# A change to a kernel

A Trainium2 kernel in Tile for eight cores. Each change is traced through the code before it is run; then its result is given, and at the end why.

## The inputs

From the reference program:

~~~python
kernel_name = 'mk_adaln_ffn_d1_seqx_r2_178a76'
~~~

The reference program's inputs, by name, type and shape, before any split over the cores:

~~~text
x: bfloat16 [2, 2048, 512]
cond_1024: bfloat16 [2, 512]
L0_cond_weight: bfloat16 [512, 512]
L0_ffn_gate_w: bfloat16 [2, 512]
L0_ffn_w1: bfloat16 [2, 512, 2048]
L0_ffn_b1: bfloat16 [2, 2048]
L0_ffn_w2: bfloat16 [2, 2048, 512]
L0_ffn_b2: bfloat16 [2, 512]
L0_ffn_sw1: bfloat16 [512, 2048]
L0_ffn_sb1: bfloat16 [2048]
L0_ffn_sw2: bfloat16 [2048, 512]
L0_ffn_sb2: bfloat16 [512]
~~~

## The kernel

This version passes the check below.

~~~python
import concourse.bass as bass
import concourse.tile as tile
from concourse import mybir
from concourse.libnrt import PhysicalAddress, get_dma_mask_from_physical, logical_to_physical_core_id
from concourse.masks import make_identity
BF = mybir.dt.bfloat16
F32 = mybir.dt.float32
F16 = mybir.dt.float16
I32 = mybir.dt.int32
U32 = mybir.dt.uint32
ACT = mybir.ActivationFunctionType
ALU = mybir.AluOpType
P = 128
D = 512
HID = 2048
NJ = HID // P
T = 512
def input_shard_spec():
    return {
        "x": ("core_a", ("core_b", "hbm"), None),
        "cond_1024": ("core_a", None),
    }
def kernel(tc, ins, outs):
    nc = tc.nc
    x_d = ins["x"].flatten_outer_dims() if hasattr(ins["x"], "flatten_outer_dims") else ins["x"]
    x_d = ins["x"][:, :, :].flatten_outer_dims()
    y_d = ins["cond_1024"]
    W_d = ins["L0_cond_weight"]
    gw_d = ins["L0_ffn_gate_w"]
    w1_d, b1_d = ins["L0_ffn_w1"], ins["L0_ffn_b1"]
    w2_d, b2_d = ins["L0_ffn_w2"], ins["L0_ffn_b2"]
    sw1_d, sb1_d = ins["L0_ffn_sw1"], ins["L0_ffn_sb1"]
    sw2_d, sb2_d = ins["L0_ffn_sw2"], ins["L0_ffn_sb2"]
    out_d = outs[0][:, :, :].flatten_outer_dims()
    xs_dram = nc.dram_tensor("xs_scratch", [T, D], BF)
    ys_dram = [nc.dram_tensor(f"ys_scratch{h}", [T, D // 2], BF) for h in range(2)]
    H = D // 2
    PE, DVE, AC, POOL = nc.tensor, nc.vector, nc.scalar, nc.gpsimd
    ET = mybir.EngineType
    sync_data = mybir.DependencyInfo(mybir.DependencyClass.Sync, mybir.DependencyReason.DATA)
    from contextlib import ExitStack
    with ExitStack() as ctx:
        cst = ctx.enter_context(tc.tile_pool(name="cst", bufs=1))
        wp = ctx.enter_context(tc.tile_pool(name="wp", bufs=1))
        hp = ctx.enter_context(tc.tile_pool(name="hp", bufs=1))
        mid = ctx.enter_context(tc.tile_pool(name="mid", bufs=1))
        ps = ctx.enter_context(tc.tile_pool(name="ps", bufs=5, space=bass.MemoryType.PSUM))
        pt = ctx.enter_context(tc.tile_pool(name="pt", bufs=2, space=bass.MemoryType.PSUM))
        pm = ctx.enter_context(tc.tile_pool(name="pm", bufs=1, space=bass.MemoryType.PSUM))
        def mm():
            return ps.tile([P, 512], F32, name="mm")
        def tpt():
            return pt.tile([P, 512], BF, name="tp")
        def small():
            return pm.tile([P, 512], F32, name="small")
        def rev(ap):
            (pst, pn), (st_, n) = ap.ap
            return bass.AP(ap.tensor, ap.offset + (n - 1) * st_, [[pst, pn], [-st_, n]])
        order = tc.manual_schedule(engines={ET.PE, ET.Activation, ET.DVE, ET.SP})
        order.__enter__()
        warm = cst.tile([P, 512], BF, name="warm")
        DVE.memset(warm[:], 0.0)
        eps = cst.tile([P, 1], F32, name="eps")
        DVE.memset(eps[:], 1e-8)
        ident = cst.tile([P, P], BF, name="ident")
        make_identity(nc, ident[:])
        yst = cst.tile([4, P], BF, name="yst")
        st = cst.tile([68, P], BF, name="st")
        x_sb = mid.tile([P, 4, D], BF, name="x_sb")
        W_sb = mid.tile([P, 4, D], BF, name="W_sb")
        AC.dma_start(out=yst[:], in_=y_d[:, :].rearrange("a (c p) -> (a c) p", p=P))
        Wv = W_d[:, :].rearrange("(c p) d -> p c d", p=P)
        AC.dma_start(out=W_sb[:, 1, :], in_=Wv[:, 1, :])
        pre = cst.tile([P, 1], F32, name="pre")
        AC.activation(pre[:], eps[:], ACT.Sqrt)
        AC.dma_start(out=st[0:8, :], in_=gw_d[:, :].rearrange("e (c p) -> (e c) p", p=P))
        xv = x_d.rearrange("(c p) d -> p c d", p=P)
        for h, i0, i1 in ((0, 0, 1), (1, 2, 4)):
            nc.sync.dma_start(out=x_sb[:, :, h * H:(h + 1) * H], in_=xv[:, :, h * H:(h + 1) * H])
            nc.sync.dma_start(out=W_sb[:, i0:i1, :], in_=Wv[:, i0:i1, :])
        nc.sync.dma_start(out=st[8:24, :], in_=sb1_d[:].rearrange("(c p) -> c p", p=P))
        wt = {n: wp.tile([P, 8192], BF, name=n) for n in ("sw1", "w1a", "w1b", "w2a", "w2b", "sw2")}
        v1 = {n: wt[n][:].rearrange("p (k h) -> p k h", k=4) for n in ("sw1", "w1a", "w1b")}
        v2 = {n: wt[n][:].rearrange("p (j d) -> p j d", j=NJ) for n in ("w2a", "w2b", "sw2")}
        src1 = {"sw1": sw1_d[:, :], "w1a": w1_d[0, :, :], "w1b": w1_d[1, :, :]}
        src2 = {"sw2": sw2_d[:, :], "w2a": w2_d[0, :, :], "w2b": w2_d[1, :, :]}
        def load1(n, q, nq):
            w = HID // nq
            return nc.sync.dma_start(
                out=v1[n][:, :, q * w:(q + 1) * w],
                in_=src1[n].rearrange("(k p) h -> p k h", p=P)[:, :, q * w:(q + 1) * w])
        def load2(n, q, nq):
            w = NJ // nq
            nc.sync.dma_start(
                out=v2[n][:, q * w:(q + 1) * w, :],
                in_=src2[n].rearrange("(j p) d -> p j d", p=P)[:, q * w:(q + 1) * w, :])
        for q in range(4):
            load1("sw1", q, 4)
        load1("w1a", 0, 2)
        load1("w1b", 0, 2)
        load1("w1a", 2, 4)
        ones = cst.tile([P, P], BF, name="ones")
        POOL.memset(ones[:], 1.0)
        onef = cst.tile([P, 1], F32, name="onef")
        POOL.memset(onef[:], 1.0)
        tri = cst.tile([P, P], BF, name="tri")
        POOL.memset(tri[:], 1.0)
        POOL.affine_select(out=tri[:], in_=tri[:], pattern=[[1, P]], compare_op=ALU.is_gt,
                           fill=0.0, base=0, channel_multiplier=-1)
        tok = cst.tile([P, 4], F32, name="tok")
        POOL.iota(tok[:], pattern=[[P, 4]], base=0, channel_multiplier=1,
                  allow_small_or_imprecise_dtypes=True)
        rtok = cst.tile([P, 4], F32, name="rtok")
        POOL.tensor_scalar(rtok[:], tok[:], -1.0, float(T - 1), ALU.mult, ALU.add)
        POOL.dma_start(out=st[24:56, :], in_=b1_d[:, :].rearrange("e (c p) -> (e c) p", p=P))
        POOL.dma_start(out=st[56:64, :], in_=b2_d[:, :].rearrange("e (c p) -> (e c) p", p=P))
        POOL.dma_start(out=st[64:68, :], in_=sb2_d[:].rearrange("(c p) -> c p", p=P))
        hr = [hp.tile([P, NJ, T], BF, name=f"h{e}") for e in range(2)]
        POOL.memset(hr[0][:, 0, :], 0.0)
        wps = small()
        def warmup(n, w):
            for _ in range(n):
                PE.matmul(wps[:, 0:w], lhsT=warm[:, 0:P], rhs=warm[:, 0:w], start=True, stop=True)
        warmup(5, 512)
        tps = tpt()
        PE.transpose(tps[:, 0:4], yst[:], ident[0:4, 0:4])
        ycol = cst.tile([P, 4], F32, name="ycol")
        DVE.tensor_scalar(ycol[:], tps[:, 0:4], float(D) ** -0.5, None, ALU.mult)
        ysq = cst.tile([P, 4], BF, name="ysq")
        DVE.tensor_tensor(ysq[:], ycol[:], ycol[:], ALU.mult)
        xT = mid.tile([P, 4, T], BF, name="xT", tag="s4d")
        W2 = mid.tile([P, 4, D], BF, name="W2", tag="s4b")
        Wp = mid.tile([P, 4, D], BF, name="Wp", tag="s4c")
        xcT = mid.tile([P, 4, T], BF, name="xcT")
        dcol = cst.tile([P, 4], F32, name="dcol")
        def x_cols(i, eng):
            tp = tpt()
            for c in range(4):
                PE.transpose(tp[:, c * P:(c + 1) * P], x_sb[:, c, i * P:(i + 1) * P], ident[:])
            if eng is DVE:
                DVE.tensor_copy(xT[:, i, :], tp[:])
            else:
                AC.copy(xT[:, i, :], tp[:])
        def w_scaled(i, sq):
            DVE.tensor_scalar(Wp[:, i, :], W_sb[:, i, :], ycol[:, i:i + 1], None, ALU.mult)
            if sq is AC:
                AC.square(W2[:, i, :], W_sb[:, i, :])
            else:
                sq.tensor_tensor(W2[:, i, :], W_sb[:, i, :], W_sb[:, i, :], ALU.mult)
        accs = [mm() for _ in range(4)]
        def xc(oc, i):
            PE.matmul(accs[oc][:], lhsT=Wp[:, i, oc * P:(oc + 1) * P], rhs=xT[:, i, :],
                      start=(i == 0), stop=(i == 3))
        w_scaled(0, POOL)
        x_cols(0, DVE)
        x_cols(1, AC)
        warmup(1, 128)
        w_scaled(1, AC)
        xc(0, 0)
        xc(1, 0)
        x_cols(2, DVE)
        x_cols(3, AC)
        w_scaled(2, AC)
        w_scaled(3, DVE)
        xc(2, 0)
        xc(3, 0)
        for oc in range(4):
            xc(oc, 1)
        tps2 = tpt()
        PE.transpose(tps2[:, 0:68], st[:], ident[0:68, 0:68])
        bcol = cst.tile([P, 68], F32, name="bcol")
        DVE.tensor_copy(bcol[:], tps2[:, 0:68])
        dg = cst.tile([P, 4], F32, name="dg")
        DVE.tensor_tensor(dg[:], bcol[:, 4:8], bcol[:, 0:4], ALU.subtract)
        dps = small()
        for o in range(4):
            for i in range(4):
                PE.matmul(dps[:, o:o + 1], lhsT=W2[:, i, o * P:(o + 1) * P], rhs=ysq[:, i:i + 1],
                          start=(i == 0), stop=(i == 3))
        AC.activation(dcol[:], dps[:, 0:4], ACT.Sqrt, bias=eps[:])
        DVE.reciprocal(dcol[:], dcol[:])
        DVE.tensor_tensor(dg[:], dg[:], dcol[:], ALU.mult)
        dgs = cst.tile([P, 2, 4], BF, name="dgs")
        DVE.tensor_copy(dgs[:, 0, :], dg[:])
        DVE.tensor_tensor(dgs[:, 1, :], dg[:], dgs[:, 0, :], ALU.subtract)
        for oc in range(4):
            for i in (2, 3):
                xc(oc, i)
            if oc % 2 == 0:
                AC.activation(xcT[:, oc, :], accs[oc][:], ACT.Copy, scale=dcol[:, oc:oc + 1])
            else:
                DVE.tensor_scalar(xcT[:, oc, :], accs[oc][:], dcol[:, oc:oc + 1], None, ALU.mult)
        drp = mm()
        for oc in range(4):
            for m in range(2):
                PE.matmul(drp[:, oc * P:(oc + 1) * P], lhsT=dgs[:, m, oc:oc + 1].to_broadcast([P, P]), rhs=ident[:],
                          start=(m == 0), stop=(m == 1))
        hs = hp.tile([P, NJ, T], BF, name="hs")
        def g1s(js, between=None):
            for j in js:
                acc = mm()
                for k in range(4):
                    if k == 1 and between:
                        between()
                    PE.matmul(acc[:], lhsT=v1["sw1"][:, k, j * P:(j + 1) * P], rhs=xcT[:, k, :],
                              start=(k == 0), stop=(k == 3))
                AC.activation(hs[:, j, :], acc[:], ACT.Relu, bias=bcol[:, 8 + j:9 + j])
        vcol = cst.tile([P, 4], F32, name="vcol")
        junk = mid.tile([P, 4, D], BF, name="junk", tag="s4e")
        for i in range(4):
            DVE.scalar_tensor_tensor(junk[:, i, :], W_sb[:, i, :], ycol[:, i:i + 1], drp[:], ALU.mult, ALU.mult,
                                     accum_out=vcol[:, i:i + 1])
        vs = cst.tile([P, 4, 2], BF, name="vs")
        DVE.tensor_copy(vs[:, :, 0], vcol[:])
        DVE.tensor_tensor(vs[:, :, 1], vcol[:], vs[:, :, 0], ALU.subtract)
        xtok = mid.tile([P, 4, D], BF, name="xtok", tag="s4a")
        def to_rows(c):
            tp = tpt()
            for o in range(4):
                PE.transpose(tp[:, o * P:(o + 1) * P], xcT[:, o, c * P:(c + 1) * P], ident[:])
            AC.copy(xtok[:, c, :], tp[:])
        g1s((0, 1))
        to_rows(0)
        g1s((2,))
        to_rows(1)
        to_rows(2)
        scp = small()
        for c in range(4):
            for i in range(4):
                PE.matmul(scp[:, 2 * c:2 * c + 2], lhsT=xT[:, i, c * P:(c + 1) * P], rhs=vs[:, i, :],
                          start=(i == 0), stop=(i == 3))
        score = cst.tile([P, 4], F32, name="score")
        DVE.tensor_reduce(score[:], scp[:, 0:8].rearrange("p (c s) -> p c s", s=2),
                          mybir.AxisListType.X, ALU.add)
        selb = cst.tile([P, 5], BF, name="selb")
        POOL.memset(selb[:, 4:5], 0.0)
        DVE.tensor_scalar(selb[:, 0:4], score[:], 0.0, None, ALU.is_gt)
        t1 = cst.tile([P, 4], F32, name="t1")
        DVE.tensor_tensor(t1[:], selb[:, 0:4], rtok[:], ALU.mult)
        DVE.tensor_tensor(t1[:], t1[:], tok[:], ALU.add)
        g1s((3,))
        cup = small()
        PE.matmul(cup[:, 0:5], lhsT=tri[:], rhs=selb[:], start=True, stop=False)
        for c in range(4):
            PE.matmul(cup[:, c + 1:5], lhsT=ones[:], rhs=selb[:, c:c + 1].to_broadcast([P, 4 - c]),
                      start=False, stop=(c == 3))
        to_rows(3)
        posi = cst.tile([P, 4], I32, name="posi")
        DVE.tensor_tensor(posi[:], t1[:], cup[:, 0:4], ALU.subtract)
        cntf = cst.tile([P, 2], F32, name="cntf")
        DVE.tensor_copy(cntf[:, 1:2], cup[:, 4:5])
        DVE.tensor_scalar(cntf[:, 0:1], cup[:, 4:5], -1.0, float(T), ALU.mult, ALU.add)
        cnt = cst.tile([P, 3], I32, name="cnt")
        DVE.tensor_scalar(cnt[:, 0:2], cntf[:], 1.0, None, ALU.max)
        wide = cst.tile([P, 1], F32, name="wide")
        DVE.tensor_scalar(wide[:], cntf[:, 0:1], 0.5, float(T), ALU.is_lt, ALU.mult)
        DVE.tensor_tensor(cnt[:, 2:3], wide[:], cntf[:, 0:1], ALU.add)
        scat = []
        for c in range(4):
            w_ = POOL.indirect_dma_start(
                out=xs_dram[:, :], out_offset=bass.IndirectOffsetOnAxis(ap=posi[:, c:c + 1].bitcast(U32), axis=0),
                in_=xtok[:, c, :], in_offset=None).ins
            for o_ in scat:
                tc.declare_no_dep(w_, o_, reason="the slots of two tokens differ")
            scat.append(w_)
        none = cst.tile([P, 2], F32, name="none")
        POOL.tensor_scalar(none[:], cntf[:], 0.5, None, ALU.is_lt)
        off = cst.tile([P, 2], F32, name="off")
        POOL.tensor_scalar(off[:], none[:], -1e30, None, ALU.mult)
        b1e = cst.tile([P, 2, NJ], F32, name="b1e")
        for e in range(2):
            last_b = POOL.tensor_scalar(b1e[:, e, :], bcol[:, 24 + 16 * e:40 + 16 * e], off[:, e:e + 1], None, ALU.add).ins
        kb = cst.tile([P, 4], F32, name="kb")
        POOL.tensor_tensor(kb[:], bcol[:, 56:60], bcol[:, 60:64], ALU.add)
        POOL.tensor_tensor(kb[:], kb[:], bcol[:, 64:68], ALU.add)
        tc.add_manual_dep(load1("w1a", 3, 4).ins, last_b.name, sync_data, reason="after the scatters are issued")
        xso = mid.tile([P, 4, D], BF, name="xso", tag="s4b")
        for h in range(2):
            rl = nc.sync.dma_start(out=xso[:, :, h * H:(h + 1) * H],
                                   in_=xs_dram[:, :].rearrange("(c p) d -> p c d", p=P)[:, :, h * H:(h + 1) * H]).ins
            for w_ in scat:
                tc.add_manual_dep(rl, w_.name, sync_data, reason="every scatter fills some slots")
        load2("w2a", 0, 2)
        load2("w2b", 0, 2)
        load1("w1b", 1, 2)
        load2("w2a", 1, 2)
        load2("w2b", 1, 2)
        for q in range(2):
            load2("sw2", q, 2)
        g1s(range(4, 7))
        nreg = [PE.value_load(cnt[0:1, e:e + 1], min_val=1, max_val=T) for e in range(2)]
        srs = [PE.shape_register(e) for e in range(2)]
        PE.move_shape([srs[0]], [[(1, nreg[0])]])
        PE.move_shape([srs[1]], [[(-1, nreg[1])]])
        areg = [AC.value_load(cnt[0:1, e:e + 1], min_val=1, max_val=T) for e in range(2)]
        asr = [AC.shape_register(e) for e in range(2)]
        AC.move_shape([asr[0]], [[(1, areg[0])]])
        AC.move_shape([asr[1]], [[(-1, areg[1])]])
        dreg = DVE.value_load(cnt[0:1, 1:2], min_val=1, max_val=T)
        dsr = DVE.shape_register(0)
        DVE.move_shape([dsr], [[(-1, dreg)]])
        def pe_(e, ap):
            return (ap if e == 0 else rev(ap)).shape_from_register(srs[e])
        def a_(e, ap):
            return (ap if e == 0 else rev(ap)).shape_from_register(asr[e])
        def d_(ap):
            return rev(ap).shape_from_register(dsr)
        g1s(range(7, 10))
        wreg = PE.value_load(cnt[0:1, 2:3], min_val=1, max_val=T)
        wsr = PE.shape_register(2)
        PE.move_shape([wsr], [[(1, wreg)]])
        g1s(range(10, 13))
        xsT = mid.tile([P, 4, T], BF, name="xsT")
        def to_cols(o):
            tp = tpt()
            for b in range(4):
                PE.transpose(tp[:, b * P:(b + 1) * P], xso[:, b, o * P:(o + 1) * P], ident[:])
            if o != 1:
                DVE.tensor_copy(xsT[:, o, :], tp[:])
            else:
                AC.copy(xsT[:, o, :], tp[:])
        to_cols(0)
        to_cols(1)
        g1s((13,))
        to_cols(2)
        to_cols(3)
        rb = cst.tile([P, 32], F32, name="rb")
        DVE.tensor_scalar(rb[:], bcol[:, 24:56], 0.0, None, ALU.max)
        nneg = cst.tile([P, 1], F32, name="nneg")
        DVE.tensor_scalar(nneg[:], none[:, 1:2], -1.0, None, ALU.mult)
        cacc = [mid.tile([P, D], F32, name=f"cacc{e}") for e in range(2)]
        for j in range(NJ):
            for e in range(2):
                wv = v2["w2a" if e == 0 else "w2b"]
                if True:
                    r_ = rb[:, 16 * e + j:16 * e + j + 1]
                    if j == 0:
                        DVE.tensor_scalar(cacc[e][:], wv[:, 0, :], r_, None, ALU.mult)
                    else:
                        DVE.scalar_tensor_tensor(cacc[e][:], wv[:, j, :], r_, cacc[e][:], ALU.mult, ALU.add)
        csp = mid.tile([P, 2, D], BF, name="csp", tag="s4b")
        for e in range(2):
            DVE.tensor_copy(csp[:, e, :], cacc[e][:])
        for j in range(NJ):
            pair = [mm(), mm()]
            for ks in ((0, 1), (2, 3)) if j == 0 else ((0, 1, 2, 3),):
                for e in range(2):
                    wv = v1["w1a" if e == 0 else "w1b"]
                    for k in ks:
                        PE.matmul(pe_(e, pair[e][:]), lhsT=wv[:, k, j * P:(j + 1) * P], rhs=pe_(e, xsT[:, k, :]),
                                  start=(k == 0), stop=(k == 3))
            for e in range(2):
                AC.activation(a_(e, hr[e][:, j, :]), a_(e, pair[e][:]), ACT.Relu, bias=b1e[:, e, j:j + 1])
        ysb_ = mid.tile([P, 2, 2, T], BF, name="ysb", tag="s4e")
        yso_ = mid.tile([P, 2, 4, H], BF, name="yso", tag="s4c")
        yr_ = mid.tile([P, 2, 4, H], BF, name="yr", tag="s4d")
        ysb, yso, yr = ([t_[:, h] for h in range(2)] for t_ in (ysb_, yso_, yr_))
        z = mid.tile([P, 8, H], F32, name="z")
        ke = cst.tile([P, 8], F32, name="ke")
        def expert_constants():
            cep = small()
            for e in range(2):
                for o in range(4):
                    PE.matmul(cep[:, 4 * e + o:4 * e + o + 1], lhsT=csp[:, e, o * P:(o + 1) * P],
                              rhs=ones[:, 0:1], start=True, stop=True)
            kc = cst.tile([P, 8], F32, name="kc")
            DVE.tensor_tensor(kc[:, 0:4], cep[:, 4:8], kb[:], ALU.add)
            DVE.tensor_tensor(kc[:, 4:8], cep[:, 0:4], kb[:], ALU.add)
            kd = cst.tile([P, 4], F32, name="kd")
            DVE.tensor_tensor(kd[:], kc[:, 4:8], kc[:, 0:4], ALU.subtract)
            DVE.scalar_tensor_tensor(ke[:, 0:4], kd[:], none[:, 0:1], kc[:, 0:4], ALU.mult, ALU.add)
            DVE.scalar_tensor_tensor(ke[:, 4:8], kd[:], nneg[:], kc[:, 4:8], ALU.mult, ALU.add)
        yacc = [None] * 4
        def g2r(dc, js):
            if js[0] == 0:
                yacc[dc] = mm()
            acc = yacc[dc]
            for j in js:
                for e in range(2):
                    wv = v2["w2a" if e == 0 else "w2b"]
                    lhsT = wv[:, j, dc * P:(dc + 1) * P]
                    if j == 0 and e == 0:
                        PE.matmul(acc[:].shape_from_register(wsr), lhsT=lhsT,
                                  rhs=hr[0][:, 0, :].shape_from_register(wsr), start=True, stop=False)
                    else:
                        PE.matmul(pe_(e, acc[:]), lhsT=lhsT, rhs=pe_(e, hr[e][:, j, :]),
                                  start=False, stop=(j == NJ - 1 and e == 1))
        def y_out(dc):
            h, q = dc // 2, dc % 2
            AC.activation(a_(0, ysb[h][:, q, :]), a_(0, yacc[dc][:]), ACT.Identity, bias=ke[:, dc:dc + 1])
            DVE.tensor_scalar(d_(ysb[h][:, q, :]), d_(yacc[dc][:]), ke[:, 4 + dc:5 + dc], None, ALU.add)
        def y_rows(h):
            for b2_ in range(2):
                tp = tpt()
                for b in range(2):
                    for q in range(2):
                        PE.transpose(tp[:, b * H + q * P:b * H + (q + 1) * P],
                                     ysb[h][:, q, (2 * b2_ + b) * P:(2 * b2_ + b + 1) * P], ident[:])
                dst = yso[h][:, 2 * b2_:2 * b2_ + 2, :].rearrange("p b d -> p (b d)")
                if b2_ == 0:
                    DVE.tensor_copy(dst, tp[:])
                else:
                    AC.copy(dst, tp[:])
            nc.sync.dma_start(out=ys_dram[h][:, :].rearrange("(c p) d -> p c d", p=P), in_=yso[h])
            for c in range(4):
                POOL.indirect_dma_start(
                    out=yr[h][:, c, :], out_offset=None, in_=ys_dram[h][:, :],
                    in_offset=bass.IndirectOffsetOnAxis(ap=posi[:, c:c + 1].bitcast(U32), axis=0))
        g2r(0, range(NJ))
        g2r(1, range(NJ))
        g2r(2, range(11))
        expert_constants()
        g2r(2, range(11, NJ))
        y_out(0)
        y_out(1)
        g2r(3, range(4))
        y_out(2)
        y_rows(0)
        g2r(3, range(4, NJ))
        y_out(3)
        g1s((14,))
        g1s((15,), lambda: y_rows(1))
        rcv = [wp.tile([P, 4, 8, H], BF, name=f"rcv{h}", tag=("w1a", "w1b")[h]) for h in range(2)]
        recv = [rcv[q // 4][:, q % 4] for q in range(8)]
        osb = mid.tile([P, 8, H], BF, name="osb", tag="s4a")
        parts = [(q, q % 4, q // 4 * H, q // 4 * H + H) for q in range(6)]
        parts += [(q, q % 4, lo, lo + P) for q in (6, 7) for lo in (H, H + P)]
        for q, c, lo, hi in parts:
            w, f = hi - lo, lo % H
            acc = mm()
            for j in range(NJ):
                PE.matmul(acc[:, 0:w], lhsT=hs[:, j, c * P:(c + 1) * P], rhs=v2["sw2"][:, j, lo:hi],
                          start=(j == 0), stop=(j == NJ - 1))
            DVE.tensor_tensor(z[:, q, f:f + w], x_sb[:, c, lo:hi], yr[lo // H][:, c, f:f + w], ALU.add)
            DVE.tensor_tensor(osb[:, q, f:f + w], acc[:, 0:w], z[:, q, f:f + w], ALU.add)
        order.__exit__(None, None, None)
        ov = out_d.rearrange("(r c p) d -> c p r d", r=8, p=P)
        far = range(4, 8)
        with tc.collective(replica_groups=[list(range(8))], shared_outs=[r[:] for r in rcv], sems=9) as cc:
            for arm in tc.SwitchCoreId([ET.Pool, ET.SP], n=256):
                rank = arm.logical % 8
                phys = [logical_to_physical_core_id(arm.logical - rank + r, arm.node_id_4 & 1, trn_type="TRN2")
                        for r in range(8)]
                masks = [get_dma_mask_from_physical(ph, phys[0]) for ph in phys]
                if rank == 0:
                    inc = [bin(m).count("1") for m in masks]
                    cc.wait_entry_barrier(synchronizes=[r[:] for r in rcv])
                    for q in range(7):
                        cc.wait_inc(cc.sems[q], (2 if q == 6 else 1) * sum(inc[1:]), acquire=[recv[q]])
                    cc.wait_inc(cc.sems[7], 2 * sum(inc[1:4]), acquire=[recv[7][:, 1:4]])
                    cc.wait_inc(cc.sems[8], 2 * sum(inc[4:8]), acquire=[recv[7][:, 4:8]])
                    writes = []
                    for q in range(8):
                        c, lo = q % 4, q // 4 * H
                        sets = [(ov[c][:, r0:r1, lo:lo + H], recv[q][:, r0:r1, :])
                                for r0, r1 in ([(1, 8)] if q < 7 else [(1, 4), (4, 8)])]
                        sets.insert(0, (ov[c][:, 0, lo:lo + H], osb[:, q, :]))
                        for o_ap, i_ap in sets:
                            w_ = nc.sync.dma_start(out=o_ap, in_=i_ap).ins
                            for o_ in writes:
                                tc.declare_no_dep(w_, o_, reason="disjoint rows or columns of out")
                            writes.append(w_)
                else:
                    pa = PhysicalAddress.from_phys(phys[0])
                    for q, c, lo, hi in parts:
                        w, f = hi - lo, lo % H
                        sem = cc.sems[8 if q == 7 and rank in far else q]
                        cc.remote_dma(recv[q][:, rank, f:f + w], osb[:, q, f:f + w], remote_sem=sem,
                                      pid=pa.pnc, routing_id=pa.rid, dma_engine_mask=masks[rank])
~~~

## The check

Each version is built for the chip and then run in the instruction-level simulator with its race detector on. The run must end, and the outputs must be finite and agree with the reference within bounds. A version can fail by a data race, a semaphore race, a deadlock, NaN or inf, wrong values, a read of memory that it has not written, or a refusal by the build. The simulator fills memory that was never written with NaN and refuses most reads of bytes that still belong to an earlier tile. Tile gives a tile its slot at its first write; tiles of one tag take their slots in the order in which the code first writes them, while other ready work may be reordered; a deadlock over slots is found when the kernel is built.

## Change 1, to the kernel above

~~~diff
--- before.py
+++ after.py
@@ -7,7 +7,7 @@
 F32 = mybir.dt.float32
 F16 = mybir.dt.float16
 I32 = mybir.dt.int32
-U32 = mybir.dt.uint32
+U16 = mybir.dt.uint16
 ACT = mybir.ActivationFunctionType
 ALU = mybir.AluOpType
 P = 128
@@ -32,8 +32,6 @@
     sw1_d, sb1_d = ins["L0_ffn_sw1"], ins["L0_ffn_sb1"]
     sw2_d, sb2_d = ins["L0_ffn_sw2"], ins["L0_ffn_sb2"]
     out_d = outs[0][:, :, :].flatten_outer_dims()
-    xs_dram = nc.dram_tensor("xs_scratch", [T, D], BF)
-    ys_dram = [nc.dram_tensor(f"ys_scratch{h}", [T, D // 2], BF) for h in range(2)]
     H = D // 2
     PE, DVE, AC, POOL = nc.tensor, nc.vector, nc.scalar, nc.gpsimd
     ET = mybir.EngineType
@@ -98,7 +96,14 @@
             load1("sw1", q, 4)
         load1("w1a", 0, 2)
         load1("w1b", 0, 2)
-        load1("w1a", 2, 4)
+        load1("w1a", 1, 2)
+        load1("w1b", 1, 2)
+        load2("w2a", 0, 2)
+        load2("w2b", 0, 2)
+        load2("w2a", 1, 2)
+        load2("w2b", 1, 2)
+        for q in range(2):
+            load2("sw2", q, 2)
         ones = cst.tile([P, P], BF, name="ones")
         POOL.memset(ones[:], 1.0)
         onef = cst.tile([P, 1], F32, name="onef")
@@ -112,6 +117,26 @@
                   allow_small_or_imprecise_dtypes=True)
         rtok = cst.tile([P, 4], F32, name="rtok")
         POOL.tensor_scalar(rtok[:], tok[:], -1.0, float(T - 1), ALU.mult, ALU.add)
+        NI = T + 4
+        low16 = cst.tile([P, 16], I32, name="low16")
+        POOL.iota(low16[:], pattern=[[1, 16]], base=0, channel_multiplier=0)
+        wcol = cst.tile([P, 32], I32, name="wcol")
+        POOL.iota(wcol[:], pattern=[[1, 32]], base=0, channel_multiplier=0)
+        tokh = cst.tile([P, 4], F16, name="tokh")
+        POOL.tensor_copy(tokh[:], tok[:])
+        pmod = cst.tile([P, 16], I32, name="pmod")
+        POOL.iota(pmod[:], pattern=[[0, 16]], base=0, channel_multiplier=1)
+        selp = cst.tile([P, 16], F16, name="selp")
+        grp = cst.tile([P, 8], F16, name="grp")
+        POOL.memset(grp[:], 1.0)
+        POOL.affine_select(out=grp[:], in_=grp[:], pattern=[[-16, 8]], compare_op=ALU.is_ge,
+                           fill=0.0, base=0, channel_multiplier=1)
+        POOL.affine_select(out=grp[:], in_=grp[:], pattern=[[16, 8]], compare_op=ALU.is_ge,
+                           fill=0.0, base=15, channel_multiplier=-1)
+        idx_s = cst.tile([P, 33], U16, name="idx_s")
+        idx_t = cst.tile([P, 33], U16, name="idx_t")
+        POOL.memset(idx_s[:, 32:33], 0)
+        POOL.memset(idx_t[:, 32:33], 0)
         POOL.dma_start(out=st[24:56, :], in_=b1_d[:, :].rearrange("e (c p) -> (e c) p", p=P))
         POOL.dma_start(out=st[56:64, :], in_=b2_d[:, :].rearrange("e (c p) -> (e c) p", p=P))
         POOL.dma_start(out=st[64:68, :], in_=sb2_d[:].rearrange("(c p) -> c p", p=P))
@@ -122,6 +147,8 @@
             for _ in range(n):
                 PE.matmul(wps[:, 0:w], lhsT=warm[:, 0:P], rhs=warm[:, 0:w], start=True, stop=True)
         warmup(5, 512)
+        DVE.tensor_scalar(pmod[:], pmod[:], 15, None, ALU.bitwise_and)
+        DVE.tensor_tensor(selp[:], pmod[:], low16[:], ALU.is_equal)
         tps = tpt()
         PE.transpose(tps[:, 0:4], yst[:], ident[0:4, 0:4])
         ycol = cst.tile([P, 4], F32, name="ycol")
@@ -213,17 +240,8 @@
         vs = cst.tile([P, 4, 2], BF, name="vs")
         DVE.tensor_copy(vs[:, :, 0], vcol[:])
         DVE.tensor_tensor(vs[:, :, 1], vcol[:], vs[:, :, 0], ALU.subtract)
-        xtok = mid.tile([P, 4, D], BF, name="xtok", tag="s4a")
-        def to_rows(c):
-            tp = tpt()
-            for o in range(4):
-                PE.transpose(tp[:, o * P:(o + 1) * P], xcT[:, o, c * P:(c + 1) * P], ident[:])
-            AC.copy(xtok[:, c, :], tp[:])
         g1s((0, 1))
-        to_rows(0)
         g1s((2,))
-        to_rows(1)
-        to_rows(2)
         scp = small()
         for c in range(4):
             for i in range(4):
@@ -244,9 +262,18 @@
         for c in range(4):
             PE.matmul(cup[:, c + 1:5], lhsT=ones[:], rhs=selb[:, c:c + 1].to_broadcast([P, 4 - c]),
                       start=False, stop=(c == 3))
-        to_rows(3)
         posi = cst.tile([P, 4], I32, name="posi")
         DVE.tensor_tensor(posi[:], t1[:], cup[:, 0:4], ALU.subtract)
+        pq = cst.tile([P, 2, 4], I32, name="pq")
+        DVE.tensor_scalar(pq[:, 0, :], posi[:], 15, None, ALU.bitwise_and)
+        DVE.tensor_scalar(pq[:, 1, :], posi[:], 4, None, ALU.logical_shift_right)
+        oh_m = cst.tile([P, 4, 16], F16, name="oh_m")
+        DVE.tensor_tensor(oh_m[:], low16[:].unsqueeze(1).to_broadcast([P, 4, 16]),
+                          pq[:, 0, :].unsqueeze(2).to_broadcast([P, 4, 16]), ALU.is_equal)
+        oh_w = cst.tile([P, 4, 32], F16, name="oh_w")
+        DVE.tensor_tensor(oh_w[:], wcol[:].unsqueeze(1).to_broadcast([P, 4, 32]),
+                          pq[:, 1, :].unsqueeze(2).to_broadcast([P, 4, 32]), ALU.is_equal)
+        DVE.tensor_tensor(oh_w[:], oh_w[:], tokh[:].unsqueeze(2).to_broadcast([P, 4, 32]), ALU.mult)
         cntf = cst.tile([P, 2], F32, name="cntf")
         DVE.tensor_copy(cntf[:, 1:2], cup[:, 4:5])
         DVE.tensor_scalar(cntf[:, 0:1], cup[:, 4:5], -1.0, float(T), ALU.mult, ALU.add)
@@ -255,39 +282,34 @@
         wide = cst.tile([P, 1], F32, name="wide")
         DVE.tensor_scalar(wide[:], cntf[:, 0:1], 0.5, float(T), ALU.is_lt, ALU.mult)
         DVE.tensor_tensor(cnt[:, 2:3], wide[:], cntf[:, 0:1], ALU.add)
-        scat = []
+        g1s((4,))
+        ixp = small()
         for c in range(4):
-            w_ = POOL.indirect_dma_start(
-                out=xs_dram[:, :], out_offset=bass.IndirectOffsetOnAxis(ap=posi[:, c:c + 1].bitcast(U32), axis=0),
-                in_=xtok[:, c, :], in_offset=None).ins
-            for o_ in scat:
-                tc.declare_no_dep(w_, o_, reason="the slots of two tokens differ")
-            scat.append(w_)
+            PE.matmul(ixp[:, 0:32], lhsT=oh_m[:, c, :].unsqueeze(1).to_broadcast([P, 8, 16]), rhs=oh_w[:, c, :],
+                      start=(c == 0), stop=(c == 3))
+        DVE.tensor_copy(idx_s[:, 0:32], ixp[:, 0:32])
+        xsT = mid.tile([P, 4, NI], BF, name="xsT")
+        for k in range(4):
+            POOL.indirect_copy(xsT[:, k, :], xcT[:, k, :], idx_s[:], i_know_this_is_slow=True)
+        slw = cst.tile([P, 4, 8], F16, name="slw")
+        DVE.tensor_tensor(slw[:], posi[:].unsqueeze(2).to_broadcast([P, 4, 8]),
+                          grp[:].unsqueeze(1).to_broadcast([P, 4, 8]), ALU.mult)
         none = cst.tile([P, 2], F32, name="none")
         POOL.tensor_scalar(none[:], cntf[:], 0.5, None, ALU.is_lt)
         off = cst.tile([P, 2], F32, name="off")
         POOL.tensor_scalar(off[:], none[:], -1e30, None, ALU.mult)
         b1e = cst.tile([P, 2, NJ], F32, name="b1e")
         for e in range(2):
-            last_b = POOL.tensor_scalar(b1e[:, e, :], bcol[:, 24 + 16 * e:40 + 16 * e], off[:, e:e + 1], None, ALU.add).ins
+            POOL.tensor_scalar(b1e[:, e, :], bcol[:, 24 + 16 * e:40 + 16 * e], off[:, e:e + 1], None, ALU.add)
         kb = cst.tile([P, 4], F32, name="kb")
         POOL.tensor_tensor(kb[:], bcol[:, 56:60], bcol[:, 60:64], ALU.add)
         POOL.tensor_tensor(kb[:], kb[:], bcol[:, 64:68], ALU.add)
-        tc.add_manual_dep(load1("w1a", 3, 4).ins, last_b.name, sync_data, reason="after the scatters are issued")
-        xso = mid.tile([P, 4, D], BF, name="xso", tag="s4b")
-        for h in range(2):
-            rl = nc.sync.dma_start(out=xso[:, :, h * H:(h + 1) * H],
-                                   in_=xs_dram[:, :].rearrange("(c p) d -> p c d", p=P)[:, :, h * H:(h + 1) * H]).ins
-            for w_ in scat:
-                tc.add_manual_dep(rl, w_.name, sync_data, reason="every scatter fills some slots")
-        load2("w2a", 0, 2)
-        load2("w2b", 0, 2)
-        load1("w1b", 1, 2)
-        load2("w2a", 1, 2)
-        load2("w2b", 1, 2)
-        for q in range(2):
-            load2("sw2", q, 2)
-        g1s(range(4, 7))
+        g1s((5,))
+        iyp = small()
+        PE.matmul(iyp[:, 0:32], lhsT=selp[:].unsqueeze(1).to_broadcast([P, 8, 16]),
+                  rhs=slw[:].rearrange("p c g -> p (c g)"), start=True, stop=True)
+        DVE.tensor_copy(idx_t[:, 0:32], iyp[:, 0:32])
+        g1s((6,))
         nreg = [PE.value_load(cnt[0:1, e:e + 1], min_val=1, max_val=T) for e in range(2)]
         srs = [PE.shape_register(e) for e in range(2)]
         PE.move_shape([srs[0]], [[(1, nreg[0])]])
@@ -309,21 +331,7 @@
         wreg = PE.value_load(cnt[0:1, 2:3], min_val=1, max_val=T)
         wsr = PE.shape_register(2)
         PE.move_shape([wsr], [[(1, wreg)]])
-        g1s(range(10, 13))
-        xsT = mid.tile([P, 4, T], BF, name="xsT")
-        def to_cols(o):
-            tp = tpt()
-            for b in range(4):
-                PE.transpose(tp[:, b * P:(b + 1) * P], xso[:, b, o * P:(o + 1) * P], ident[:])
-            if o != 1:
-                DVE.tensor_copy(xsT[:, o, :], tp[:])
-            else:
-                AC.copy(xsT[:, o, :], tp[:])
-        to_cols(0)
-        to_cols(1)
-        g1s((13,))
-        to_cols(2)
-        to_cols(3)
+        g1s(range(10, 16))
         rb = cst.tile([P, 32], F32, name="rb")
         DVE.tensor_scalar(rb[:], bcol[:, 24:56], 0.0, None, ALU.max)
         nneg = cst.tile([P, 1], F32, name="nneg")
@@ -347,15 +355,12 @@
                 for e in range(2):
                     wv = v1["w1a" if e == 0 else "w1b"]
                     for k in ks:
-                        PE.matmul(pe_(e, pair[e][:]), lhsT=wv[:, k, j * P:(j + 1) * P], rhs=pe_(e, xsT[:, k, :]),
+                        PE.matmul(pe_(e, pair[e][:]), lhsT=wv[:, k, j * P:(j + 1) * P], rhs=pe_(e, xsT[:, k, 0:T]),
                                   start=(k == 0), stop=(k == 3))
             for e in range(2):
                 AC.activation(a_(e, hr[e][:, j, :]), a_(e, pair[e][:]), ACT.Relu, bias=b1e[:, e, j:j + 1])
-        ysb_ = mid.tile([P, 2, 2, T], BF, name="ysb", tag="s4e")
-        yso_ = mid.tile([P, 2, 4, H], BF, name="yso", tag="s4c")
-        yr_ = mid.tile([P, 2, 4, H], BF, name="yr", tag="s4d")
-        ysb, yso, yr = ([t_[:, h] for h in range(2)] for t_ in (ysb_, yso_, yr_))
-        z = mid.tile([P, 8, H], F32, name="z")
+        ysb = mid.tile([P, 4, T], BF, name="ysb", tag="s4e")
+        yT = mid.tile([P, 4, NI], BF, name="yT")
         ke = cst.tile([P, 8], F32, name="ke")
         def expert_constants():
             cep = small()
@@ -386,26 +391,9 @@
                         PE.matmul(pe_(e, acc[:]), lhsT=lhsT, rhs=pe_(e, hr[e][:, j, :]),
                                   start=False, stop=(j == NJ - 1 and e == 1))
         def y_out(dc):
-            h, q = dc // 2, dc % 2
-            AC.activation(a_(0, ysb[h][:, q, :]), a_(0, yacc[dc][:]), ACT.Identity, bias=ke[:, dc:dc + 1])
-            DVE.tensor_scalar(d_(ysb[h][:, q, :]), d_(yacc[dc][:]), ke[:, 4 + dc:5 + dc], None, ALU.add)
-        def y_rows(h):
-            for b2_ in range(2):
-                tp = tpt()
-                for b in range(2):
-                    for q in range(2):
-                        PE.transpose(tp[:, b * H + q * P:b * H + (q + 1) * P],
-                                     ysb[h][:, q, (2 * b2_ + b) * P:(2 * b2_ + b + 1) * P], ident[:])
-                dst = yso[h][:, 2 * b2_:2 * b2_ + 2, :].rearrange("p b d -> p (b d)")
-                if b2_ == 0:
-                    DVE.tensor_copy(dst, tp[:])
-                else:
-                    AC.copy(dst, tp[:])
-            nc.sync.dma_start(out=ys_dram[h][:, :].rearrange("(c p) d -> p c d", p=P), in_=yso[h])
-            for c in range(4):
-                POOL.indirect_dma_start(
-                    out=yr[h][:, c, :], out_offset=None, in_=ys_dram[h][:, :],
-                    in_offset=bass.IndirectOffsetOnAxis(ap=posi[:, c:c + 1].bitcast(U32), axis=0))
+            AC.activation(a_(0, ysb[:, dc, :]), a_(0, yacc[dc][:]), ACT.Identity, bias=ke[:, dc:dc + 1])
+            DVE.tensor_scalar(d_(ysb[:, dc, :]), d_(yacc[dc][:]), ke[:, 4 + dc:5 + dc], None, ALU.add)
+            POOL.indirect_copy(yT[:, dc, :], ysb[:, dc, :], idx_t[:], i_know_this_is_slow=True)
         g2r(0, range(NJ))
         g2r(1, range(NJ))
         g2r(2, range(11))
@@ -415,11 +403,8 @@
         y_out(1)
         g2r(3, range(4))
         y_out(2)
-        y_rows(0)
         g2r(3, range(4, NJ))
         y_out(3)
-        g1s((14,))
-        g1s((15,), lambda: y_rows(1))
         rcv = [wp.tile([P, 4, 8, H], BF, name=f"rcv{h}", tag=("w1a", "w1b")[h]) for h in range(2)]
         recv = [rcv[q // 4][:, q % 4] for q in range(8)]
         osb = mid.tile([P, 8, H], BF, name="osb", tag="s4a")
@@ -431,8 +416,11 @@
             for j in range(NJ):
                 PE.matmul(acc[:, 0:w], lhsT=hs[:, j, c * P:(c + 1) * P], rhs=v2["sw2"][:, j, lo:hi],
                           start=(j == 0), stop=(j == NJ - 1))
-            DVE.tensor_tensor(z[:, q, f:f + w], x_sb[:, c, lo:hi], yr[lo // H][:, c, f:f + w], ALU.add)
-            DVE.tensor_tensor(osb[:, q, f:f + w], acc[:, 0:w], z[:, q, f:f + w], ALU.add)
+                if j == NJ - 2:
+                    for o in range(w // P):
+                        PE.matmul(acc[:, o * P:(o + 1) * P], lhsT=yT[:, lo // P + o, c * P:(c + 1) * P], rhs=ident[:],
+                                  start=False, stop=False)
+            DVE.tensor_tensor(osb[:, q, f:f + w], acc[:, 0:w], x_sb[:, c, lo:hi], ALU.add)
         order.__exit__(None, None, None)
         ov = out_d.rearrange("(r c p) d -> c p r d", r=8, p=P)
         far = range(4, 8)
~~~

### Trace

1. Hunks in order.
- `U32` becomes `U16`.
- The DRAM tensors `xs_dram` and `ys_dram` go.
- All `load1` and `load2` weight loads now sit together on the SP queue.
- New constants in `cst`: `low16`, `wcol`, `tokh`, `pmod`, `selp`, `grp`, `idx_s`, `idx_t`.
- Two DVE ops on `pmod`/`selp` follow the warmup.
- `xtok`/`to_rows` go.
- DVE gains `pq`, `oh_m`, `oh_w`.
- Scatters become PE matmuls into `ixp` (pool `pm`), then four `indirect_copy` into `xsT` of 516 columns.
- `slw` and `iyp` give `idx_t`.
- `xso`, its reloads and `to_cols` go; `g1s` is regrouped.
- `xsT` is read through `0:T`.
- `ysb` is reshaped; `yT` is new; `yso`, `yr`, `z`, `y_rows` go.
- `y_out` ends in an `indirect_copy`.
- The output loop adds `yT` into `acc` by identity matmuls, and one DVE add remains.

2. Removed names. `U32` was used only in the two `IndirectOffsetOnAxis` calls, both removed. `xtok`, `xso`, `z`, `yr`, `to_cols` and `y_rows` have no remaining reader. `last_b` lost its assignment along with its only use. `H` and `load1`/`load2` remain defined. The manual dependencies on `scat` ordered DRAM traffic that no longer exists, so nothing is left uncovered.

3. Weight loads. `load1("w1a", 0, 2)` covers columns 0..1023 and `load1("w1a", 1, 2)` covers 1024..2047; the old quarters 2 and 3 are replaced exactly. `w1b` has both halves, `w2a`, `w2b` and `sw2` both halves. Each `wt` tile has its own slot at that time, so no load waits for compute.

4. Is `idx_s` the inverse permutation? An unselected token has `t1` = tok, so `posi` = tok minus the selected count before it. A selected one has `t1` = 511, so `posi` = 511 minus that count. Slots 0..511 are therefore each hit once. `oh_m[p,c,m]` is 1 where `posi & 15` = m; `oh_w[p,c,w]` holds the token number where `posi >> 4` = w. The matmul over c = 0..3 gives `ixp[m, w]` = token of slot 16w + m%16, with one nonzero term. For token 5 unselected at slot 3, m = 3 and w = 0 receive 5. Slot 511 is m = 15, w = 31, inside 32 columns. `tok` reaches 511 and fp16 holds integers to 2048, so the product and the fp32 sum are exact. The copy to U16 is of whole non-negative values.

5. Index layout. The broadcast `[P, 8, 16]` makes output partition q carry m = q%16, so each group of 16 partitions holds the whole list, index i at partition i%16, column i//16. The Trainium skill gives GpSimd core k partitions 16k to 16k+15, which matches a per-core list. That `indirect_copy` consumes indices in this wrapped order is not printed; the construction is coherent with it in both directions. `NI` = 516 needs ceil(516/16) = 33 columns, and `idx_s`, `idx_t` have 33. Column 32 is set by `POOL.memset(idx_s[:, 32:33], 0)`, likewise for `idx_t`, so the four spare outputs take element 0 and no unwritten index is read. All indices are below 512, the row length of `xcT[:, k, :]` and `ysb[:, dc, :]`.

6. Is `idx_t` right? `grp[p,g]` keeps 1 where p - 16g >= 0 and 15 - p + 16g >= 0, so g = p//16. `slw[p,c,g]` is `posi` there. `iyp[m, 8c+g]` sums over p with p%16 = m%16 and p//16 = g: one partition, p = 16g + m. The token is 128c + p = 16(8c+g) + m, so column w = 8c+g is exactly the wrapped list. Last case c = 3, g = 7, m = 15: token 511, column 31. `selp` is finished by DVE from `pmod & 15` against `low16`, whose values come from two iotas with the right steps.

7. Operand legality. `bitwise_and` and `logical_shift_right` act on I32 in and I32 out with integer immediates. Comparisons produce 0 or 1 in F16 from I32 inputs below 2^24. All DVE pairs are full 128-partition tiles starting at partition 0, so the two-quadrant hang on the Trainium skill's VectorE page does not arise. The `indirect_copy` operands are SBUF only, which satisfies GpSimd's lack of PSUM access. A 3-D stationary pattern with a step-0 middle dimension has 128 columns; the builder's acceptance is not printed, though the `dgs` matmul already uses a step-0 stationary in one dimension. That stays a residual build risk.

8. `small()` has one slot: `wps`, `dps`, `scp`, `cup`, `ixp`, `iyp`, `cep`. Does the manual order close a loop? `ixp` needs `cup` released by `posi` and the two `cntf` ops, all on DVE before the `idx_s` copy. PE's `ixp` needs `oh_w`, earlier on DVE. `iyp` needs `slw` and the release of `ixp`, whose reader `DVE.tensor_copy(idx_s...)` precedes `slw`. `cep` needs the `idx_t` copy, long before. No cycle here.

9. `mm()` has five slots. `g1s` groups are 0,1; 2; 3; 4; 5; 6; 7..9; 10..15: sixteen distinct j, so all of `hs` is written before the output loop. `yacc` holds at most four, all read by `y_out` before the first output `acc` is needed. In the other queues the pool engine waits only on earlier operations, such as `xcT`, `idx_s`, `ysb`, `idx_t`. The early DVE `selp` waits on Pool iotas that depend on nothing from DVE. There is no wait in a ring.

10. Pool work between `indirect_copy` and `none`, `b1e`: these feed `nneg` on DVE and the expert bias on ACT; they themselves wait for nothing after them. Slow only.

11. Experts. `xsT[:, k, 0:T]` is a two-dimension pattern with n = 512, so `rev` begins at slot 511, not 515. The slice therefore keeps expert 1's slots aligned.

12. Is `ysb` full before it is gathered? Counts n0 + n1 = 512, and where one is zero the register is 1 while the other is 512. ACT writes from the front, DVE from the back, so all 512 columns are written; `indirect_copy` follows both and Tile tracks that read. `ysb` follows `junk` in `s4e`, whose writer is long done.

13. Output accumulation. For q = 0, `acc[:, 0:256]` starts at j = 0; after j = 14, o = 0,1 add `yT[:, o, 0:128]` transposed through `ident`, giving token rows and 128 columns at `acc[:, o*128:]`. Then j = 15 stops. For q = 4, `lo` = 256, `lo // P` = 2. For q = 7 second half, `lo` = 384, w = 128, one matmul with chunk 3 into columns 0..127. The start set the bits of every column, so `start=False` adds. The final DVE op has one PSUM input and one SBUF input.

14. Space. `z` frees 8192 bytes; `yT` takes 4128, `xsT` grows 32, the small tiles take about 1 KiB before padding. The total falls. `rcv` still takes the slots of `w1a` and `w1b`, 16384 bytes each, after the last expert matmul.

15. Weighing. No ordering, slot or value fault turned up. The riskiest new access is the gather through `idx_s` with 516 outputs, closed by `POOL.memset(idx_s[:, 32:33], 0)` and the one-hot matmul; the remaining doubt is the builder's rules for `indirect_copy` and the 3-D stationary operand. The forecast is a pass, with a build refusal as the chief alternative.

Verdict before the run: it passes the check (chance of passing: 77 in 100).

### Result

The version was refused by the build.

~~~text
AssertionError: matmul: the stationary operand (lhsT) lowers to [[64, 128], [0, 8], [1, 16]], which must be a [K, M] pattern with exactly one free dimension (got 3 dims including the partition dim); slice or rearrange lhsT so its free dims merge (the compiler back end: "RHS AP can only have one free dimension")
~~~

## Trying a fix

Step 7 named this operand but left it as a residual doubt. The message's [[64, 128], [0, 8], [1, 16]] is `oh_m[:, c, :].unsqueeze(1).to_broadcast([P, 8, 16])` in the `ixp` matmul: a row of 4 x 16 = 64 elements over 128 partitions, then a step-0 repeat of 8 and a run of 16. No single step walks both dims, so they cannot merge, and outside the DoubleRow modes a stationary operand may have only one free dimension. The `dgs` operand repeats one element and has one. The `iyp` matmul repeats the slip with `selp`. A repair can store all 128 columns, column q holding the value for q % 16. Widening `low16`, `pmod`, `selp` and `oh_m` does that on the operands alone and keeps the replicated index lists.

~~~diff
--- before.py
+++ after.py
@@ -119,13 +119,13 @@
         POOL.tensor_scalar(rtok[:], tok[:], -1.0, float(T - 1), ALU.mult, ALU.add)
         NI = T + 4
-        low16 = cst.tile([P, 16], I32, name="low16")
-        POOL.iota(low16[:], pattern=[[1, 16]], base=0, channel_multiplier=0)
+        low16 = cst.tile([P, P], I32, name="low16")
+        POOL.iota(low16[:], pattern=[[1, P]], base=0, channel_multiplier=0)
         wcol = cst.tile([P, 32], I32, name="wcol")
         POOL.iota(wcol[:], pattern=[[1, 32]], base=0, channel_multiplier=0)
         tokh = cst.tile([P, 4], F16, name="tokh")
         POOL.tensor_copy(tokh[:], tok[:])
-        pmod = cst.tile([P, 16], I32, name="pmod")
-        POOL.iota(pmod[:], pattern=[[0, 16]], base=0, channel_multiplier=1)
-        selp = cst.tile([P, 16], F16, name="selp")
+        pmod = cst.tile([P, P], I32, name="pmod")
+        POOL.iota(pmod[:], pattern=[[0, P]], base=0, channel_multiplier=1)
+        selp = cst.tile([P, P], F16, name="selp")
         grp = cst.tile([P, 8], F16, name="grp")
         POOL.memset(grp[:], 1.0)
@@ -148,4 +148,5 @@
                 PE.matmul(wps[:, 0:w], lhsT=warm[:, 0:P], rhs=warm[:, 0:w], start=True, stop=True)
         warmup(5, 512)
+        DVE.tensor_scalar(low16[:], low16[:], 15, None, ALU.bitwise_and)
         DVE.tensor_scalar(pmod[:], pmod[:], 15, None, ALU.bitwise_and)
         DVE.tensor_tensor(selp[:], pmod[:], low16[:], ALU.is_equal)
@@ -268,7 +269,7 @@
         DVE.tensor_scalar(pq[:, 0, :], posi[:], 15, None, ALU.bitwise_and)
         DVE.tensor_scalar(pq[:, 1, :], posi[:], 4, None, ALU.logical_shift_right)
-        oh_m = cst.tile([P, 4, 16], F16, name="oh_m")
-        DVE.tensor_tensor(oh_m[:], low16[:].unsqueeze(1).to_broadcast([P, 4, 16]),
-                          pq[:, 0, :].unsqueeze(2).to_broadcast([P, 4, 16]), ALU.is_equal)
+        oh_m = cst.tile([P, 4, P], F16, name="oh_m")
+        DVE.tensor_tensor(oh_m[:], low16[:].unsqueeze(1).to_broadcast([P, 4, P]),
+                          pq[:, 0, :].unsqueeze(2).to_broadcast([P, 4, P]), ALU.is_equal)
         oh_w = cst.tile([P, 4, 32], F16, name="oh_w")
         DVE.tensor_tensor(oh_w[:], wcol[:].unsqueeze(1).to_broadcast([P, 4, 32]),
@@ -286,5 +287,5 @@
         ixp = small()
         for c in range(4):
-            PE.matmul(ixp[:, 0:32], lhsT=oh_m[:, c, :].unsqueeze(1).to_broadcast([P, 8, 16]), rhs=oh_w[:, c, :],
+            PE.matmul(ixp[:, 0:32], lhsT=oh_m[:, c, :], rhs=oh_w[:, c, :],
                       start=(c == 0), stop=(c == 3))
         DVE.tensor_copy(idx_s[:, 0:32], ixp[:, 0:32])
@@ -307,5 +308,5 @@
         g1s((5,))
         iyp = small()
-        PE.matmul(iyp[:, 0:32], lhsT=selp[:].unsqueeze(1).to_broadcast([P, 8, 16]),
+        PE.matmul(iyp[:, 0:32], lhsT=selp[:],
                   rhs=slw[:].rearrange("p c g -> p (c g)"), start=True, stop=True)
         DVE.tensor_copy(idx_t[:, 0:32], iyp[:, 0:32])
~~~

Both stationary operands become one contiguous run of 128 columns, and masking `low16` with 15 gives column q the value q % 16, so both index lists stay the same. The four tiles grow by 2016 bytes per partition, less than the 8192 that `z` frees. The refusal came before any `indirect_copy` was built, so its rules on 516 outputs and 33 index columns remain the main risk, along with its wrapped index order. Chance of passing: 77 in 100.

The patched version passed the check.

The run confirms that contiguous stationary operands pass build and check, with the wrapped index lists intact; the patched version was not run on a chip. The patch cures the fault for the check and adds no order. It gives up 2016 bytes per partition and one more DVE op. Copying the narrow `oh_m` and `selp` into wide tiles before the matmuls would be another place, untested. No run tested the `selp` hunk alone.

## Why change 1 failed

The rule that decides the case, exactly one free dimension for lhsT, comes from the message. The two free dims here would merge into one only where the outer step equals the inner step times the inner count, 16 x 1 = 16; the broadcast's outer step is 0.

Before the change each stationary operand was a plain slice along one row or a single broadcast element, so each had one free dim.

On a chip. The build refuses this version, so no program exists and nothing reaches a chip.

The trace in hindsight. Step 7 went wrong. It reached the right operand, "A 3-D stationary pattern with a step-0 middle dimension has 128 columns", then set it aside as "a residual build risk" beside the remark that "the `dgs` matmul already uses a step-0 stationary in one dimension". That precedent has one free dim and does not cover an operand with two.

Counting free dims on every stationary operand in the printed code would have shown that all the others, the new `yT` one included, have one and only the `oh_m` and `selp` ones have two.

Step 15 kept a build refusal as "the chief alternative" and still forecast a pass. The index arithmetic of steps 4 to 6 and the byte counts of step 14 recount correctly, and the patched version keeps the same `indirect_copy` calls.

To carry over. When a change broadcasts, slices or rearranges a matmul's lhsT, write out its [step, count] pairs and check that, outside the DoubleRow modes, the free dims merge into one. A step-0 dim of count 8 in front of a step-1 dim of count 16 does not merge, whereas a lone step-0 dim is a single free dim.
